# A change to a kernel

A Trainium2 kernel in raw Bass. Each change is traced through the code before it is run; then its result is given, and at the end why.

## The inputs

From the reference program:

~~~python
kernel_name = 'mk_gnn_resnorm_d1_gnn_r8_697fc6'
~~~

The reference program's inputs, by name, type and shape:

~~~text
x: float32 [6250, 256]
src: int32 [100000]
dst: int32 [100000]
L0_gnn_Wq: float32 [256, 256]
L0_gnn_bq: float32 [256]
L0_gnn_Wk: float32 [256, 256]
L0_gnn_bk: float32 [256]
L0_gnn_Wv: float32 [256, 256]
L0_gnn_bv: float32 [256]
L0_gnn_Wp: float32 [256, 256]
L0_gnn_bp: float32 [256]
L0_gnn_ln_g: float32 [256]
L0_gnn_ln_b: float32 [256]
L0_gnn_W1: float32 [1024, 256]
L0_gnn_b1: float32 [1024]
L0_gnn_W2: float32 [256, 1024]
L0_gnn_b2: float32 [256]
~~~

## The kernel

This version passes the check below.

~~~python
import concourse.bass as bass
from concourse import mybir
from contextlib import ExitStack
P = 128
NODES, EDGES, C, H = 6250, 100000, 256, 8
HD = C // H
HIDDEN = 4 * C
TILES_PER_BATCH = 4
BATCHES_PER_GROUP = 3
TPG = TILES_PER_BATCH * BATCHES_PER_GROUP
EDGE_TILES = -(-EDGES // P)
GROUPS = -(-EDGE_TILES // TPG)
GROUPS += GROUPS % 2
BATCHES = GROUPS * BATCHES_PER_GROUP
SLOTS = 2 * BATCHES_PER_GROUP
TURNS = GROUPS // 2
ACC = C + H
TB = 125
NODE_TILES = NODES // TB
SB_TILES = 2
SB = TB * SB_TILES
SUPERBLOCKS = NODE_TILES // SB_TILES
KC = C // P
FC = HIDDEN // P
CLIP = 10.0
SCALE = float(HD) ** -0.5
EPS = 1e-5
NEWTON = 4
ROOT_STEPS = 4 + 3 * NEWTON
ROOT_MAGIC = float(0x5F3759DF)
NO_NODE = 1 << 20
def gnn_program(nc, xT, x, w_qkvT, b_qkv, wpT, bp, ln_gb, w1T, b1, w2T, b2, edge_src, edge_dst, bases, out):
    f32, bf16, i32 = mybir.dt.float32, mybir.dt.bfloat16, mybir.dt.int32
    ALU, ACT, AX = mybir.AluOpType, mybir.ActivationFunctionType, mybir.AxisListType
    kv_dram = nc.dram_tensor("kv_rows", [NODES, 2 * C], f32).ap()
    q_dram = nc.dram_tensor("q_parts", [NODES + P, 3 * C], bf16).ap()
    agg_dram = nc.dram_tensor("agg_rows", [NODES + P, ACC], f32).ap()
    ctx = ExitStack()
    with ctx:
        def sb(name, shape, dt=f32):
            return ctx.enter_context(nc.sbuf_tensor(name, shape, dt))
        def sem(name):
            return ctx.enter_context(nc.semaphore(name))
        iota_row = sb("iota_row", [P, P])
        iota_col = sb("iota_col", [P, 1])
        ident = sb("ident", [P, P])
        zeros16 = sb("zeros16", [P, 3 * C], bf16)
        wqkv_sb = sb("wqkv_sb", [P, KC, 3 * C])
        bqkv_sb = sb("bqkv_sb", [P, 3 * C])
        wp_sb = sb("wp_sb", [P, KC, C])
        w1_sb = sb("w1_sb", [P, KC, HIDDEN])
        w2_sb = sb("w2_sb", [P, FC, C])
        bp_sb = sb("bp_sb", [P, C])
        b2_sb = sb("b2_sb", [P, C])
        lngb_sb = sb("lngb_sb", [P, KC, 2])
        b1_sb = sb("b1_sb", [P, FC])
        bases_sb = sb("bases_sb", [1, GROUPS], i32)
        xT_sb = sb("xT_sb", [P, 2, KC, TB])
        q_full = sb("q_full", [P, 2, C])
        q_rest = sb("q_rest", [P, 2, 2, C])
        q_out = sb("q_out", [P, 2, 3 * C], bf16)
        kv_out = sb("kv_out", [P, 2, 2 * C])
        src_sb = sb("src_sb", [P, 2, TPG], i32)
        dst_sb = sb("dst_sb", [P, 2, TPG + 2], i32)
        dloc = sb("dloc", [P, 2, TPG + 2])
        qwin = sb("qwin", [P, 2, 3 * C], bf16)
        kv = sb("kv", [P, SLOTS, TILES_PER_BATCH, 2 * C])
        onehot = sb("onehot", [P, SLOTS, TILES_PER_BATCH, P])
        onehotT = sb("onehotT", [P, 2, TILES_PER_BATCH * P], bf16)
        prod = sb("prod", [P, 2, TILES_PER_BATCH * C])
        score = sb("score", [P, 2, TILES_PER_BATCH * H])
        clipped = sb("clipped", [P, 2, TILES_PER_BATCH * H])
        ev = sb("ev", [P, BATCHES_PER_GROUP, TILES_PER_BATCH, ACC])
        carry_sel = sb("carry_sel", [P, 2, P])
        acc_sb = sb("acc_sb", [P, 2, ACC])
        agg_in = sb("agg_in", [P, 2, SB_TILES, ACC])
        x_in = sb("x_in", [P, 2, SB_TILES, C])
        den = sb("den", [P, 2, SB_TILES, H])
        rden = sb("rden", [P, 2, SB_TILES, H])
        wv = sb("wv", [P, SB_TILES, C])
        wvT = sb("wvT", [P, SB_TILES, KC, TB])
        x_bp = sb("x_bp", [P, 2, SB_TILES, C])
        x_b2 = sb("x_b2", [P, 2, SB_TILES, C])
        x2 = sb("x2", [P, 2, SB_TILES, C])
        xx = sb("xx", [P, 2, SB_TILES, C])
        hn = sb("hn", [P, SB_TILES, C])
        stats = sb("stats", [P, SB_TILES, 6])
        mv = sb("mv", [P, SB_TILES, 2])
        rstd = sb("rstd", [P, SB_TILES, 5])
        hT = sb("hT", [P, KC, SB])
        hidT = sb("hidT", [P, FC, SB])
        z = sb("z", [P, SB_TILES, C])
        zstats = sb("zstats", [P, SB_TILES, 6])
        zmv = sb("zmv", [P, SB_TILES, 2])
        zrstd = sb("zrstd", [P, SB_TILES, 5])
        y_out = sb("y_out", [P, 2, SB_TILES, C])
        bank = [ctx.enter_context(nc.psum_tensor(f"bank{i}", [P, 512], f32)) for i in range(4)]
        quad = ctx.enter_context(nc.psum_tensor("quad", [P, 4, 512], f32))
        s_w = sem("weights_in")
        s_w3 = sem("weights3_in")
        s_id = sem("ident_steps")
        s_const = sem("constants_ready")
        s_zero = sem("tails_zeroed")
        s_x = [sem(f"xT_in{t}") for t in range(2)]
        s_mm = sem("qkv_done")
        s_qfull = sem("q_biased")
        s_qhi = sem("q_hi_done")
        s_qr1 = sem("q_rest1_done")
        s_qmid = sem("q_mid_done")
        s_qr2 = sem("q_rest2_done")
        s_qlo = sem("q_lo_done")
        s_kvb = sem("kv_biased")
        s_qst = [sem(f"q_stored{t}") for t in range(2)]
        s_kvst = [sem(f"kv_stored{t}") for t in range(2)]
        s_src = [sem(f"src_in{t}") for t in range(2)]
        s_dst = [sem(f"dst_in{t}") for t in range(2)]
        s_qwin = [sem(f"qwin_in{t}") for t in range(2)]
        s_kv = [sem(f"kv_in{t}") for t in range(SLOTS)]
        s_dloc = sem("dloc_ready")
        s_csel = sem("carry_sel_ready")
        s_oh = sem("onehot_ready")
        s_ohT = sem("onehot_transposed")
        s_ohTc = sem("onehotT_copied")
        s_qe = sem("q_rows_ready")
        s_prod = sem("prod_ready")
        s_score = sem("score_ready")
        s_clip = sem("clipped_ready")
        s_exp = sem("exp_ready")
        s_ev = sem("weighted_ready")
        s_acc = sem("batch_summed")
        s_grp = sem("group_summed")
        s_accc = sem("sums_copied")
        s_aggst = sem("sums_stored")
        s3_in = [sem(f"node_rows_in{t}") for t in range(2)]
        s3_den = sem("den_guarded")
        s3_rden = sem("den_inverted")
        s3_wv = sem("wv_ready")
        s3_wvT = sem("wv_transposed")
        s3_wvTc = sem("wvT_copied")
        s3_xbp = sem("x_bp_ready")
        s3_xb2 = sem("x_b2_ready")
        s3_y = sem("y_ready")
        s3_x2 = sem("x2_ready")
        s3_xx = sem("xx_ready")
        s3_st = sem("stats_ready")
        s3_mv = sem("mv_ready")
        s3_rs = sem("rstd_ready")
        s3_hn = sem("hn_ready")
        s3_hTp = sem("h_transposed")
        s3_hT = sem("hT_copied")
        s3_f1 = sem("ffn1_done")
        s3_gelu = sem("gelu_done")
        s3_f2 = sem("ffn2_done")
        s3_z = sem("z_ready")
        s3_zst = sem("zstats_ready")
        s3_zmv = sem("zmv_ready")
        s3_zrs = sem("zrstd_ready")
        s3_out = sem("y_out_ready")
        s3_st_out = [sem(f"out_stored{t}") for t in range(2)]
        block = ctx.enter_context(nc.Block())
        s_gate_pool = sem("gate_pool")
        s_gate_dve = sem("gate_dve")
        def turns(eng, body, count):
            body(0)
            with eng.Fori(1, count - 1) as turn:
                body(turn)
            body(count - 1)
        def exists(n, count):
            return 0 <= n < count if isinstance(n, int) else True
        @block.sync
        def _(sp):
            sp.dma_start(wqkv_sb[:], w_qkvT.rearrange("(k p) n -> p k n", p=P)).then_inc(s_w, 16)
            sp.dma_start(bqkv_sb[:], b_qkv.broadcast_to([P, 3 * C])).then_inc(s_w, 16)
            def load_x(t, turn):
                if exists(turn - 1, NODE_TILES // 2):
                    sp.wait_ge(s_mm, 2 * turn + t - 1)
                sp.dma_start(xT_sb[:, t], xT[:, bass.ds((2 * turn + t) * TB, TB)]
                             .rearrange("(k p) n -> p k n", p=P)).then_inc(s_x[t], 16)
            def store_rows(t, turn):
                row = (2 * turn + t) * TB
                sp.wait_ge(s_qlo, 2 * turn + t + 1)
                sp.dma_start(q_dram[bass.ds(row, TB), :], q_out[0:TB, t]).then_inc(s_qst[t], 16)
                sp.wait_ge(s_kvb, 2 * turn + t + 1)
                sp.dma_start(kv_dram[bass.ds(row, TB), :], kv_out[0:TB, t]).then_inc(s_kvst[t], 16)
            n1 = NODE_TILES // 2
            load_x(0, 0)
            load_x(1, 0)
            sp.dma_start(wp_sb[:], wpT.rearrange("(k p) n -> p k n", p=P)).then_inc(s_w3, 16)
            sp.dma_start(w1_sb[:], w1T.rearrange("(k p) n -> p k n", p=P)).then_inc(s_w3, 16)
            sp.dma_start(w2_sb[:], w2T.rearrange("(k p) n -> p k n", p=P)).then_inc(s_w3, 16)
            sp.dma_start(bp_sb[:], bp.broadcast_to([P, C])).then_inc(s_w3, 16)
            sp.dma_start(b2_sb[:], b2.broadcast_to([P, C])).then_inc(s_w3, 16)
            sp.dma_start(lngb_sb[:], ln_gb).then_inc(s_w3, 16)
            sp.dma_start(b1_sb[:], b1).then_inc(s_w3, 16)
            with sp.Fori(1, n1) as turn:
                for t in range(2):
                    load_x(t, turn)
                for t in range(2):
                    store_rows(t, turn - 1)
            for t in range(2):
                store_rows(t, n1 - 1)
            sp.wait_ge(s_const, 1)
            sp.dma_start(q_dram[NODES:NODES + P, :], zeros16[:]).then_inc(s_zero, 16)
            sp.dma_start(bases_sb[:], bases).then_inc(s_zero, 16)
            sp.wait_ge(s_zero, 32)
            for t in range(2):
                sp.wait_ge(s_qst[t], 16 * n1)
            def load_group(g, t, turn):
                if exists(turn - 1, TURNS):
                    for b in range(BATCHES_PER_GROUP):
                        sp.wait_ge(s_kv[t * BATCHES_PER_GROUP + b], 64 * turn)
                sp.dma_start(src_sb[:, t], edge_src[bass.ds(g, 1), :, :].rearrange("g p n -> (g p) n"))\
                    .then_inc(s_src[t], 16)
                if exists(turn - 1, TURNS):
                    sp.wait_ge(s_dloc, g - 1)
                sp.dma_start(dst_sb[:, t], edge_dst[bass.ds(g, 1), :, :].rearrange("g p n -> (g p) n"))\
                    .then_inc(s_dst[t], 16)
                base = sp.value_load(bases_sb[0:1, bass.ds(g, 1)], min_val=0, max_val=NODES - 1)
                if exists(turn - 1, TURNS):
                    sp.wait_ge(s_qe, BATCHES_PER_GROUP * (g - 1))
                sp.dma_start(qwin[:, t], q_dram[bass.ds(base, P), :]).then_inc(s_qwin[t], 16)
            load_group(0, 0, 0)
            load_group(1, 1, 0)
            with sp.Fori(1, TURNS) as turn:
                for t in range(2):
                    load_group(2 * turn + t, t, turn)
            sp.wait_ge(s_aggst, 16 * GROUPS)
            def load_nodes(t, turn):
                s = 2 * turn + t
                if exists(turn - 1, 1 << 20):
                    sp.wait_ge(s3_wv, s - 1)
                    sp.wait_ge(s3_xb2, s - 1)
                rows = bass.ds(s * SB, SB)
                sp.dma_start(agg_in[0:TB, t], agg_dram[rows, :].rearrange("(a p) n -> p a n", p=TB))\
                    .then_inc(s3_in[t], 16)
                sp.dma_start(x_in[0:TB, t], x[rows, :].rearrange("(a p) n -> p a n", p=TB))\
                    .then_inc(s3_in[t], 16)
            def store_nodes(t, turn):
                s = 2 * turn + t
                sp.wait_ge(s3_out, s + 1)
                sp.dma_start(out[bass.ds(s * SB, SB), :].rearrange("(a p) n -> p a n", p=TB),
                             y_out[0:TB, t]).then_inc(s3_st_out[t], 16)
            load_nodes(0, 0)
            load_nodes(1, 0)
            n3 = SUPERBLOCKS // 2
            with sp.Fori(1, n3) as turn:
                for t in range(2):
                    load_nodes(t, turn)
                    store_nodes(t, turn - 1)
            load_nodes(0, n3)
            store_nodes(0, n3 - 1)
            store_nodes(1, n3 - 1)
            store_nodes(0, n3)
            sp.wait_ge(s3_st_out[0], 16 * (n3 + 1))
            sp.wait_ge(s3_st_out[1], 16 * n3)
        @block.gpsimd
        def _(pool):
            nc.gpsimd.memset(zeros16[:], 0.0).then_inc(s_const, 1)
            nc.gpsimd.iota(iota_row[:], [[1, P]], base=0, channel_multiplier=0,
                           allow_small_or_imprecise_dtypes=True).then_inc(s_const, 1)
            nc.gpsimd.iota(iota_col[:], [[0, 1]], base=0, channel_multiplier=1,
                           allow_small_or_imprecise_dtypes=True).then_inc(s_const, 1)
            nc.gpsimd.memset(ident[:], 0.0).then_inc(s_id, 1)
            nc.gpsimd.memset(carry_sel[:], 0.0).then_inc(s_const, 1)
            nc.gpsimd.memset(acc_sb[:], 0.0).then_inc(s_const, 1)
            pool.wait_ge(s_id, 1)
            nc.gpsimd.affine_select(out=ident[:], in_=ident[:], compare_op=ALU.not_equal, fill=1.0,
                                    base=0, pattern=[[-1, P]], channel_multiplier=1).then_inc(s_const, 1)
            def rest(t, turn):
                n = 2 * turn + t
                pool.wait_ge(s_qhi, n + 1)
                nc.gpsimd.tensor_tensor(q_rest[0:TB, t, 0], q_full[0:TB, t], q_out[0:TB, t, 0:C],
                                        ALU.subtract).then_inc(s_qr1, 1)
                pool.wait_ge(s_qmid, n + 1)
                nc.gpsimd.tensor_tensor(q_rest[0:TB, t, 1], q_rest[0:TB, t, 0], q_out[0:TB, t, C:2 * C],
                                        ALU.subtract).then_inc(s_qr2, 1)
            with pool.Fori(0, NODE_TILES // 2) as turn:
                for t in range(2):
                    rest(t, turn)
            for t in range(2):
                pool.wait_ge(s_kvst[t], 16 * (NODE_TILES // 2))
            def gather(turn):
                for slot in range(SLOTS):
                    t, b = divmod(slot, BATCHES_PER_GROUP)
                    if b == 0:
                        pool.wait_ge(s_src[t], 16 * (turn + 1))
                    if exists(turn - 1, TURNS):
                        pool.wait_ge(s_ev, SLOTS * turn + slot - SLOTS + 1)
                    pool.sem_inc(s_gate_pool, 1)
                    for i in range(TILES_PER_BATCH):
                        col = b * TILES_PER_BATCH + i
                        nc.gpsimd.indirect_dma_start(
                            out=kv[:, slot, i, :], out_offset=None, in_=kv_dram,
                            in_offset=bass.IndirectOffsetOnAxis(ap=src_sb[:, t, col:col + 1], axis=0),
                        ).then_inc(s_kv[slot], 16)
            turns(pool, gather, TURNS)
            def sums(t, turn):
                s = 2 * turn + t
                pool.wait_ge(s3_in[t], 32 * (turn + 1))
                if exists(turn - 1, 1 << 20):
                    pool.wait_ge(s3_x2, s - 1)
                for a in range(SB_TILES):
                    last = nc.gpsimd.tensor_tensor(x_bp[0:TB, t, a], x_in[0:TB, t, a], bp_sb[0:TB], ALU.add)
                last.then_inc(s3_xbp, 1)
                if exists(turn - 1, 1 << 20):
                    pool.wait_ge(s3_xx, s - 1)
                for a in range(SB_TILES):
                    last = nc.gpsimd.tensor_tensor(x_b2[0:TB, t, a], x_in[0:TB, t, a], b2_sb[0:TB], ALU.add)
                last.then_inc(s3_xb2, 1)
                pool.wait_ge(s3_x2, s + 1)
                pool.wait_ge(s3_xb2, s + 1)
                if exists(turn - 1, 1 << 20):
                    pool.wait_ge(s3_z, s - 1)
                nc.gpsimd.tensor_tensor(xx[0:TB, t], x2[0:TB, t], x_b2[0:TB, t], ALU.add).then_inc(s3_xx, 1)
            pool.wait_ge(s_w3, 16 * 7)
            for t in range(2):
                sums(t, 0)
            with pool.Fori(1, SUPERBLOCKS // 2) as turn:
                for t in range(2):
                    sums(t, turn)
            sums(0, SUPERBLOCKS // 2)
        @block.tensor
        def _(pe):
            def project(t, turn):
                n = 2 * turn + t
                pe.wait_ge(s_x[t], 16 * (turn + 1))
                if exists(turn - 1, NODE_TILES // 2):
                    pe.wait_ge(s_kvb, n - 1)
                for k in range(KC):
                    nc.tensor.matmul(bank[2 + t][0:TB, 0:C], xT_sb[:, t, k], wqkv_sb[:, k, 0:C],
                                     start=(k == 0), stop=(k == KC - 1))
                for k in range(KC):
                    last = nc.tensor.matmul(quad[0:TB, t, :], xT_sb[:, t, k], wqkv_sb[:, k, C:3 * C],
                                            start=(k == 0), stop=(k == KC - 1))
                last.then_inc(s_mm, 1)
            pe.wait_ge(s_w, 32)
            for t in range(2):
                project(t, 0)
            with pe.Fori(1, NODE_TILES // 2) as turn:
                for t in range(2):
                    project(t, turn)
            def transposes(n, slot, turn):
                pe.wait_ge(s_oh, n + 1)
                if exists(n - 2, BATCHES):
                    pe.wait_ge(s_ohTc, n - 1)
                for i in range(TILES_PER_BATCH):
                    last = nc.tensor.transpose(bank[slot % 2][:, i * P:(i + 1) * P],
                                               onehot[:, slot, i], ident[:])
                last.then_inc(s_ohT, 1)
            def q_rows(n, slot, turn):
                t, b = divmod(slot, BATCHES_PER_GROUP)
                if b == 0:
                    pe.wait_ge(s_qwin[t], 16 * (turn + 1))
                pe.wait_ge(s_ohTc, n + 1)
                if exists(n - 2, BATCHES):
                    pe.wait_ge(s_prod, n - 1)
                for i in range(TILES_PER_BATCH):
                    rows = quad[:, 2 * (slot % 2) + i // 2, (i % 2) * C:(i % 2 + 1) * C]
                    for part in range(3):
                        last = nc.tensor.matmul(rows, onehotT[:, slot % 2, i * P:(i + 1) * P],
                                                qwin[:, t, part * C:(part + 1) * C],
                                                start=(part == 0), stop=(part == 2))
                last.then_inc(s_qe, 1)
            def sums(n, slot, g):
                t, b = divmod(slot, BATCHES_PER_GROUP)
                pe.wait_ge(s_ev, n + 1)
                if b == 0 and exists(g - 2, GROUPS):
                    pe.wait_ge(s_accc, g - 1)
                for i in range(TILES_PER_BATCH):
                    last = nc.tensor.matmul(bank[2 + t][:, 0:ACC], onehot[:, slot, i], ev[:, b, i],
                                            start=(b == 0 and i == 0), stop=False)
                last.then_inc(s_acc, 1)
                if b == BATCHES_PER_GROUP - 1:
                    if exists(g - 1, GROUPS):
                        pe.wait_ge(s_accc, g)
                    pe.wait_ge(s_csel, g + 1)
                    nc.tensor.matmul(bank[2 + t][:, 0:ACC], carry_sel[:, t], acc_sb[:, 1 - t],
                                     start=False, stop=True).then_inc(s_grp, 1)
            def edges(turn):
                for slot in range(SLOTS):
                    n = SLOTS * turn + slot
                    if exists(n + 1, BATCHES):
                        transposes(n + 1, (slot + 1) % SLOTS, turn)
                    q_rows(n, slot, turn)
                    if exists(n - 2, BATCHES):
                        behind = 2 * turn + (slot - 2) // BATCHES_PER_GROUP
                        sums(n - 2, (slot - 2) % SLOTS, behind)
            pe.wait_ge(s_const, 6)
            pe.wait_ge(s_kvb, NODE_TILES)
            transposes(0, 0, 0)
            turns(pe, edges, TURNS)
            for n in (BATCHES - 2, BATCHES - 1):
                sums(n, n % SLOTS, n // BATCHES_PER_GROUP)
            pe.wait_ge(s_accc, GROUPS)
            pe.wait_ge(s_w3, 16 * 7)
            def transpose_wv(s, t):
                pe.wait_ge(s3_wv, s + 1)
                if exists(s - 1, SUPERBLOCKS):
                    pe.wait_ge(s3_wvTc, s)
                for a in range(SB_TILES):
                    for k in range(KC):
                        last = nc.tensor.transpose(bank[0][:, (a * KC + k) * TB:(a * KC + k + 1) * TB],
                                                   wv[0:TB, a, k * P:(k + 1) * P], ident[0:TB, 0:TB])
                last.then_inc(s3_wvT, 1)
            def project_out(s, t):
                pe.wait_ge(s3_wvTc, s + 1)
                if exists(s - 1, SUPERBLOCKS):
                    pe.wait_ge(s3_x2, s)
                for a in range(SB_TILES):
                    for k in range(KC):
                        last = nc.tensor.matmul(bank[1][0:TB, a * C:(a + 1) * C], wvT[:, a, k],
                                                wp_sb[:, k], start=(k == 0), stop=(k == KC - 1))
                last.then_inc(s3_y, 1)
            def transpose_h(s, t):
                pe.wait_ge(s3_hn, s + 1)
                if exists(s - 1, SUPERBLOCKS):
                    pe.wait_ge(s3_hT, s)
                for k in range(KC):
                    for a in range(SB_TILES):
                        last = nc.tensor.transpose(bank[2][:, k * SB + a * TB:k * SB + (a + 1) * TB],
                                                   hn[0:TB, a, k * P:(k + 1) * P], ident[0:TB, 0:TB])
                last.then_inc(s3_hTp, 1)
            def ffn1(s, t):
                pe.wait_ge(s3_hT, s + 1)
                for pair in range(FC // 2):
                    if pair >= 2 or exists(s - 1, SUPERBLOCKS):
                        pe.wait_ge(s3_gelu, (FC // 2) * s + pair - 1)
                    for j in range(2):
                        f = 2 * pair + j
                        for k in range(KC):
                            last = nc.tensor.matmul(quad[:, pair % 2, j * SB:(j + 1) * SB],
                                                    w1_sb[:, k, f * P:(f + 1) * P], hT[:, k],
                                                    start=(k == 0), stop=(k == KC - 1))
                    last.then_inc(s3_f1, 1)
            def ffn2(s, t, a):
                pe.wait_ge(s3_gelu, (FC // 2) * (s + 1))
                if a == 0 and exists(s - 2, SUPERBLOCKS):
                    pe.wait_ge(s3_z, s - 1)
                for f in range(FC):
                    last = nc.tensor.matmul(quad[0:TB, 2 + t, a * C:(a + 1) * C],
                                            hidT[:, f, a * TB:(a + 1) * TB], w2_sb[:, f],
                                            start=(f == 0), stop=(f == FC - 1))
                last.then_inc(s3_f2, 1)
            def superblock(s, t):
                ffn1(s, t)
                more = exists(s + 1, SUPERBLOCKS)
                if more:
                    transpose_wv(s + 1, 1 - t)
                ffn2(s, t, 0)
                if more:
                    project_out(s + 1, 1 - t)
                ffn2(s, t, 1)
                if more:
                    transpose_h(s + 1, 1 - t)
            transpose_wv(0, 0)
            project_out(0, 0)
            transpose_h(0, 0)
            superblock(0, 0)
            superblock(1, 1)
            with pe.Fori(1, SUPERBLOCKS // 2) as turn:
                for t in range(2):
                    superblock(2 * turn + t, t)
            superblock(SUPERBLOCKS - 1, 0)
        @block.scalar
        def _(act):
            def parts(t, turn):
                n = 2 * turn + t
                act.wait_ge(s_qfull, n + 1)
                if exists(turn - 1, NODE_TILES // 2):
                    act.wait_ge(s_qst[t], 16 * turn)
                    act.wait_ge(s_qr2, n - 1)
                nc.scalar.activation(q_out[0:TB, t, 0:C], q_full[0:TB, t], ACT.Copy).then_inc(s_qhi, 1)
                act.wait_ge(s_qr1, n + 1)
                nc.scalar.activation(q_out[0:TB, t, C:2 * C], q_rest[0:TB, t, 0], ACT.Copy).then_inc(s_qmid, 1)
                act.wait_ge(s_qr2, n + 1)
                nc.scalar.activation(q_out[0:TB, t, 2 * C:3 * C], q_rest[0:TB, t, 1], ACT.Copy)\
                    .then_inc(s_qlo, 1)
            for t in range(2):
                parts(t, 0)
            with act.Fori(1, NODE_TILES // 2) as turn:
                for t in range(2):
                    parts(t, turn)
            def copy_onehotT(n, slot):
                act.wait_ge(s_ohT, n + 1)
                if exists(n - 2, BATCHES):
                    act.wait_ge(s_qe, n - 1)
                nc.scalar.activation(onehotT[:, slot % 2], bank[slot % 2][:], ACT.Copy).then_inc(s_ohTc, 1)
            def exponent(n, slot):
                act.wait_ge(s_clip, n + 1)
                if exists(n - 3, BATCHES):
                    act.wait_ge(s_acc, n - 2)
                nc.scalar.activation(ev[:, slot % BATCHES_PER_GROUP, :, C:ACC],
                                     clipped[:, slot % 2].rearrange("p (i h) -> p i h", h=H),
                                     ACT.Exp, scale=SCALE).then_inc(s_exp, 1)
            def finish_group(g, t):
                act.wait_ge(s_grp, g + 1)
                if exists(g - 2, GROUPS):
                    act.wait_ge(s_aggst, 16 * (g - 1))
                nc.scalar.activation(acc_sb[:, t], bank[2 + t][:, 0:ACC], ACT.Copy).then_inc(s_accc, 1)
                base = act.value_load(bases_sb[0:1, bass.ds(g, 1)], min_val=0, max_val=NODES - 1)
                act.wait_ge(s_accc, g + 1)
                if exists(g - 1, GROUPS):
                    act.wait_ge(s_aggst, 16 * g)
                act.dma_start(agg_dram[bass.ds(base, P), :], acc_sb[:, t]).then_inc(s_aggst, 16)
            def edges(turn):
                for slot in range(SLOTS):
                    n = SLOTS * turn + slot
                    t, b = divmod(slot, BATCHES_PER_GROUP)
                    if exists(n + 1, BATCHES):
                        copy_onehotT(n + 1, (slot + 1) % SLOTS)
                    exponent(n, slot)
                    g = 2 * turn + t - 1
                    if b == BATCHES_PER_GROUP - 1 and exists(g, GROUPS):
                        finish_group(g, 1 - t)
            act.wait_ge(s_const, 6)
            act.wait_ge(s_zero, 32)
            copy_onehotT(0, 0)
            turns(act, edges, TURNS)
            finish_group(GROUPS - 1, (GROUPS - 1) % 2)
            act.wait_ge(s_w3, 16 * 7)
            def copy_wvT(s, t):
                act.wait_ge(s3_wvT, s + 1)
                if exists(s - 1, SUPERBLOCKS):
                    act.wait_ge(s3_y, s)
                nc.scalar.activation(wvT[:].rearrange("p a k n -> p (a k n)"),
                                     bank[0][:, 0:SB_TILES * C * TB // P], ACT.Copy).then_inc(s3_wvTc, 1)
            def copy_hT(s, t):
                act.wait_ge(s3_hTp, s + 1)
                if exists(s - 1, SUPERBLOCKS):
                    act.wait_ge(s3_f1, (FC // 2) * s)
                for k in range(KC):
                    last = nc.scalar.activation(hT[:, k], bank[2][:, k * SB:(k + 1) * SB], ACT.Identity,
                                                scale=lngb_sb[:, k, 0:1], bias=lngb_sb[:, k, 1:2])
                last.then_inc(s3_hT, 1)
            def gelu(s, t):
                for pair in range(FC // 2):
                    act.wait_ge(s3_f1, (FC // 2) * s + pair + 1)
                    if pair == 0 and exists(s - 1, SUPERBLOCKS):
                        act.wait_ge(s3_f2, 2 * s)
                    for j in range(2):
                        f = 2 * pair + j
                        last = nc.scalar.activation(hidT[:, f], quad[:, pair % 2, j * SB:(j + 1) * SB],
                                                    ACT.Gelu, bias=b1_sb[:, f:f + 1])
                    last.then_inc(s3_gelu, 1)
            def superblock(s, t):
                gelu(s, t)
                if exists(s + 1, SUPERBLOCKS):
                    copy_wvT(s + 1, 1 - t)
                    copy_hT(s + 1, 1 - t)
            copy_wvT(0, 0)
            copy_hT(0, 0)
            superblock(0, 0)
            superblock(1, 1)
            with act.Fori(1, SUPERBLOCKS // 2) as turn:
                for t in range(2):
                    superblock(2 * turn + t, t)
            superblock(SUPERBLOCKS - 1, 0)
        @block.vector
        def _(dve):
            def biases(t, turn):
                n = 2 * turn + t
                dve.wait_ge(s_mm, n + 1)
                if exists(turn - 1, NODE_TILES // 2):
                    dve.wait_ge(s_qr1, n - 1)
                nc.vector.tensor_tensor(q_full[0:TB, t], bank[2 + t][0:TB, 0:C], bqkv_sb[0:TB, 0:C],
                                        ALU.add).then_inc(s_qfull, 1)
                if exists(turn - 1, NODE_TILES // 2):
                    dve.wait_ge(s_kvst[t], 16 * turn)
                nc.vector.tensor_tensor(kv_out[0:TB, t], quad[0:TB, t, :], bqkv_sb[0:TB, C:3 * C],
                                        ALU.add).then_inc(s_kvb, 1)
            dve.wait_ge(s_w, 32)
            for t in range(2):
                biases(t, 0)
            with dve.Fori(1, NODE_TILES // 2) as turn:
                for t in range(2):
                    biases(t, turn)
            def locate(g, t, turn):
                dve.wait_ge(s_dst[t], 16 * (turn + 1))
                if exists(g - 2, GROUPS):
                    dve.wait_ge(s_oh, BATCHES_PER_GROUP * (g - 1))
                    dve.wait_ge(s_csel, g - 1)
                nc.vector.tensor_tensor(dloc[:, t], dst_sb[:, t],
                                        dst_sb[:, t, TPG:TPG + 1].broadcast_to([P, TPG + 2]),
                                        ALU.subtract).then_inc(s_dloc, 1)
            def select_carry(g, t):
                if exists(g - 2, GROUPS):
                    dve.wait_ge(s_grp, g - 1)
                dve.wait_ge(s_dloc, g + 1)
                nc.vector.tensor_scalar(carry_sel[:, t, 0:1], iota_col[:], dloc[:, t, TPG + 1:TPG + 2], 0.0,
                                        ALU.add, ALU.is_equal).then_inc(s_csel, 1)
            def onehots(n, slot, g, turn):
                t, b = divmod(slot, BATCHES_PER_GROUP)
                if b == 0:
                    locate(g, t, turn)
                    select_carry(g, t)
                if exists(n - SLOTS, BATCHES):
                    dve.wait_ge(s_acc, n - SLOTS + 1)
                cols = dloc[:, t, b * TILES_PER_BATCH:(b + 1) * TILES_PER_BATCH]
                nc.vector.tensor_tensor(onehot[:, slot],
                                        iota_row[:].unsqueeze(1).broadcast_to([P, TILES_PER_BATCH, P]),
                                        cols.unsqueeze(2).broadcast_to([P, TILES_PER_BATCH, P]),
                                        ALU.is_equal).then_inc(s_oh, 1)
            def products(n, slot, turn):
                dve.wait_ge(s_kv[slot], 64 * (turn + 1))
                dve.wait_ge(s_qe, n + 1)
                if exists(n - 2, BATCHES):
                    dve.wait_ge(s_score, n - 1)
                h = slot % 2
                nc.vector.tensor_tensor(prod[:, h].rearrange("p (i c) -> p i c", c=C), kv[:, slot, :, 0:C],
                                        quad[:, 2 * h:2 * h + 2, :].rearrange("p a (b c) -> p (a b) c", c=C),
                                        ALU.mult).then_inc(s_prod, 1)
            def scores(n, slot):
                dve.wait_ge(s_prod, n + 1)
                if exists(n - 2, BATCHES):
                    dve.wait_ge(s_clip, n - 1)
                nc.vector.tensor_reduce(score[:, slot % 2], prod[:, slot % 2].rearrange("p (h d) -> p h d", d=HD),
                                        AX.X, ALU.add).then_inc(s_score, 1)
            def clip(n, slot):
                dve.wait_ge(s_score, n + 1)
                if exists(n - 2, BATCHES):
                    dve.wait_ge(s_exp, n - 1)
                nc.vector.tensor_scalar(clipped[:, slot % 2], score[:, slot % 2], CLIP / SCALE, -CLIP / SCALE,
                                        ALU.min, ALU.max).then_inc(s_clip, 1)
            def weight(n, slot, turn):
                dve.wait_ge(s_exp, n + 1)
                b = slot % BATCHES_PER_GROUP
                shape = [P, TILES_PER_BATCH, H, HD]
                nc.vector.tensor_tensor(ev[:, b, :, 0:C].rearrange("p i (h d) -> p i h d", d=HD),
                                        kv[:, slot, :, C:2 * C].rearrange("p i (h d) -> p i h d", d=HD),
                                        ev[:, b, :, C:ACC].unsqueeze(3).broadcast_to(shape),
                                        ALU.mult).then_inc(s_ev, 1)
            def edges(turn):
                for slot in range(SLOTS):
                    n = SLOTS * turn + slot
                    products(n, slot, turn)
                    if exists(n - 1, BATCHES):
                        weight(n - 1, (slot - 1) % SLOTS, turn)
                    scores(n, slot)
                    if exists(n + 2, BATCHES):
                        ahead = (slot + 2) % SLOTS
                        onehots(n + 2, ahead, 2 * turn + (slot + 2) // BATCHES_PER_GROUP,
                                turn + (slot + 2) // SLOTS)
                    clip(n, slot)
            dve.wait_ge(s_const, 6)
            onehots(0, 0, 0, 0)
            onehots(1, 1, 0, 0)
            turns(dve, edges, TURNS)
            weight(BATCHES - 1, SLOTS - 1, TURNS - 1)
            def normalise(s, t, turn):
                dve.wait_ge(s3_in[t], 32 * (turn + 1))
                if exists(s - 2, SUPERBLOCKS):
                    dve.wait_ge(s3_rden, s - 1)
                nc.vector.tensor_scalar(den[0:TB, t], agg_in[0:TB, t, :, C:ACC], 1e-30, None, ALU.max)\
                    .then_inc(s3_den, 1)
                dve.wait_ge(s3_den, s + 1)
                if exists(s - 1, SUPERBLOCKS):
                    dve.wait_ge(s3_wv, s)
                nc.vector.reciprocal(rden[0:TB, t], den[0:TB, t]).then_inc(s3_rden, 1)
                dve.wait_ge(s3_rden, s + 1)
                if exists(s - 1, SUPERBLOCKS):
                    dve.wait_ge(s3_wvT, s)
                nc.vector.tensor_tensor(wv[0:TB].rearrange("p a (h d) -> p a h d", d=HD),
                                        agg_in[0:TB, t, :, 0:C].rearrange("p a (h d) -> p a h d", d=HD),
                                        rden[0:TB, t].unsqueeze(3).broadcast_to([TB, SB_TILES, H, HD]),
                                        ALU.mult).then_inc(s3_wv, 1)
            def residual(s, t):
                dve.wait_ge(s3_y, s + 1)
                dve.wait_ge(s3_xbp, s + 1)
                if exists(s - 2, SUPERBLOCKS):
                    dve.wait_ge(s3_xx, s - 1)
                nc.vector.tensor_tensor(x2[0:TB, t], bank[1][0:TB, 0:SB_TILES * C]
                                        .rearrange("p (a c) -> p a c", c=C), x_bp[0:TB, t],
                                        ALU.add).then_inc(s3_x2, 1)
            def inverse_root(s, var, r, s_rs):
                v, half, shifted, y, y2 = (r[0:TB, :, c:c + 1] for c in (1, 2, 3, 0, 4))
                steps = [0]
                def step(instruction):
                    instruction.then_inc(s_rs, 1)
                    steps[0] += 1
                    dve.wait_ge(s_rs, ROOT_STEPS * s + steps[0])
                step(nc.vector.tensor_scalar(v, var, EPS, None, ALU.add))
                nc.vector.tensor_scalar(half, v, -0.5, None, ALU.mult).then_inc(s_rs, 1)
                steps[0] += 1
                step(nc.vector.tensor_scalar(shifted.bitcast(i32), v.bitcast(i32), 1, None,
                                             ALU.logical_shift_right))
                step(nc.vector.tensor_scalar(y.bitcast(i32), shifted.bitcast(i32), -1.0, ROOT_MAGIC,
                                             ALU.mult, ALU.add))
                for _ in range(NEWTON):
                    step(nc.vector.tensor_tensor(y2, y, y, ALU.mult))
                    step(nc.vector.tensor_tensor(y2, y2, half, ALU.mult))
                    step(nc.vector.scalar_tensor_tensor(y, y2, 1.5, y, ALU.add, ALU.mult))
                assert steps[0] == ROOT_STEPS
            def layer_norm(s, src, dst, st, mvt, rs, s_in, s_st, s_mv, s_rs, s_out):
                dve.wait_ge(s_in, s + 1)
                if exists(s - 1, SUPERBLOCKS):
                    dve.wait_ge(s_mv, s)
                    dve.wait_ge(s_out, s)
                for a in range(SB_TILES):
                    last = nc.vector.bn_stats(st[0:TB, a], src[0:TB, a])
                last.then_inc(s_st, 1)
                dve.wait_ge(s_st, s + 1)
                dve.sem_inc(s_gate_dve, 1)
                for a in range(SB_TILES):
                    last = nc.vector.bn_aggr(mvt[0:TB, a], st[0:TB, a])
                last.then_inc(s_mv, 1)
                dve.wait_ge(s_mv, s + 1)
                inverse_root(s, mvt[0:TB, :, 1:2], rs, s_rs)
                for a in range(SB_TILES):
                    last = nc.vector.tensor_scalar(dst[0:TB, a], src[0:TB, a], mvt[0:TB, a, 0:1], rs[0:TB, a, 0:1],
                                                   ALU.subtract, ALU.mult)
                last.then_inc(s_out, 1)
            def front_norm(s, t):
                if exists(s - 1, SUPERBLOCKS):
                    dve.wait_ge(s3_hTp, s)
                layer_norm(s, x2[:, t], hn, stats, mv, rstd, s3_x2, s3_st, s3_mv, s3_rs, s3_hn)
            def finish(s, t, turn):
                dve.wait_ge(s3_f2, 2 * (s + 1))
                dve.wait_ge(s3_xx, s + 1)
                if exists(s - 1, SUPERBLOCKS):
                    dve.wait_ge(s3_out, s)
                nc.vector.tensor_tensor(z[0:TB], quad[0:TB, 2 + t, :].rearrange("p (a c) -> p a c", c=C),
                                        xx[0:TB, t], ALU.add).then_inc(s3_z, 1)
                if exists(s - 2, SUPERBLOCKS):
                    dve.wait_ge(s3_st_out[t], 16 * turn)
                layer_norm(s, z, y_out[:, t], zstats, zmv, zrstd, s3_z, s3_zst, s3_zmv, s3_zrs, s3_out)
            def superblock(s, t, turn):
                if exists(s + 1, SUPERBLOCKS):
                    normalise(s + 1, 1 - t, turn + t)
                    residual(s + 1, 1 - t)
                    front_norm(s + 1, 1 - t)
                finish(s, t, turn)
            normalise(0, 0, 0)
            residual(0, 0)
            front_norm(0, 0)
            superblock(0, 0, 0)
            superblock(1, 1, 0)
            with dve.Fori(1, SUPERBLOCKS // 2) as turn:
                for t in range(2):
                    superblock(2 * turn + t, t, turn)
            superblock(SUPERBLOCKS - 1, 0, SUPERBLOCKS // 2)
def kernel(**inputs):
    import numpy as np
    import concourse.bacc as bacc
    from concourse.bass_utils import run_bass_kernel_spmd
    p = "L0_gnn_"
    a = {k: np.asarray(v) for k, v in inputs.items()}
    x = a["x"]
    fill = GROUPS * TPG * P - EDGES
    src = np.concatenate([a["src"], np.zeros(fill, a["src"].dtype)])
    dst = np.concatenate([a["dst"], np.full(fill, NO_NODE, a["dst"].dtype)])
    def by_group(e):
        return np.ascontiguousarray(e.reshape(GROUPS, TPG, P).transpose(0, 2, 1))
    first = np.minimum(np.arange(GROUPS) * TPG * P, (EDGES - 1) // (TPG * P) * TPG * P)
    bases = np.concatenate([np.zeros(1, dst.dtype), dst[first[1:]]])
    before = np.concatenate([np.full(1, -NO_NODE, dst.dtype), bases[:-1]])
    columns = np.stack([bases, before], axis=1)
    edge_dst = np.concatenate([by_group(dst), np.broadcast_to(columns[:, None, :], (GROUPS, P, 2))], axis=2)
    arrays = {
        "xT": x.T, "x": x,
        "w_qkvT": np.concatenate([a[p + "Wq"], a[p + "Wk"], a[p + "Wv"]], axis=0).T,
        "b_qkv": np.concatenate([a[p + "bq"], a[p + "bk"], a[p + "bv"]])[None],
        "wpT": a[p + "Wp"].T, "bp": a[p + "bp"][None],
        "ln_gb": np.stack([a[p + "ln_g"], a[p + "ln_b"]], axis=1).reshape(KC, P, 2).transpose(1, 0, 2),
        "w1T": a[p + "W1"].T, "b1": a[p + "b1"].reshape(FC, P).T,
        "w2T": a[p + "W2"].T, "b2": a[p + "b2"][None],
        "edge_src": by_group(src), "edge_dst": edge_dst, "bases": bases[None],
    }
    nc = bacc.Bacc("TRN2", target_bir_lowering=False, num_devices=1)
    args = []
    arrays = {k: np.ascontiguousarray(v) for k, v in arrays.items()}
    for name, v in arrays.items():
        args.append(nc.dram_tensor(name, v.shape, mybir.dt.from_np(v.dtype), kind="ExternalInput").ap())
    args.append(nc.dram_tensor("out", (NODES, C), mybir.dt.float32, kind="ExternalOutput").ap())
    gnn_program(nc, *args)
    r = run_bass_kernel_spmd(nc, [arrays], core_ids=[0])
    return r.results[0]["out"]
~~~

## The check

Each version is built for the chip and then run in the instruction-level simulator with its race detector on. The run must end, and the outputs must be finite and agree with the reference within bounds. A version can fail by a data race, a semaphore race, a deadlock, NaN or inf, wrong values, a read of memory that it has not written, or a refusal by the build. The simulator fills memory that was never written with NaN and refuses most reads of bytes that still belong to an earlier tile.

## Change 1, to the kernel above

~~~diff
--- before.py
+++ after.py
@@ -14,6 +14,7 @@
 BATCHES = GROUPS * BATCHES_PER_GROUP
 SLOTS = 2 * BATCHES_PER_GROUP
 TURNS = GROUPS // 2
+AHEAD = BATCHES_PER_GROUP
 ACC = C + H
 TB = 125
 NODE_TILES = NODES // TB
@@ -592,7 +593,6 @@
                 t, b = divmod(slot, BATCHES_PER_GROUP)
                 if b == 0:
                     locate(g, t, turn)
-                    select_carry(g, t)
                 if exists(n - SLOTS, BATCHES):
                     dve.wait_ge(s_acc, n - SLOTS + 1)
                 cols = dloc[:, t, b * TILES_PER_BATCH:(b + 1) * TILES_PER_BATCH]
@@ -636,14 +636,17 @@
                     if exists(n - 1, BATCHES):
                         weight(n - 1, (slot - 1) % SLOTS, turn)
                     scores(n, slot)
-                    if exists(n + 2, BATCHES):
-                        ahead = (slot + 2) % SLOTS
-                        onehots(n + 2, ahead, 2 * turn + (slot + 2) // BATCHES_PER_GROUP,
-                                turn + (slot + 2) // SLOTS)
+                    if exists(n + AHEAD, BATCHES):
+                        onehots(n + AHEAD, (slot + AHEAD) % SLOTS,
+                                2 * turn + (slot + AHEAD) // BATCHES_PER_GROUP,
+                                turn + (slot + AHEAD) // SLOTS)
                     clip(n, slot)
+                    t, b = divmod(slot, BATCHES_PER_GROUP)
+                    if b == 1:
+                        select_carry(2 * turn + t, t)
             dve.wait_ge(s_const, 6)
-            onehots(0, 0, 0, 0)
-            onehots(1, 1, 0, 0)
+            for n in range(AHEAD):
+                onehots(n, n, 0, 0)
             turns(dve, edges, TURNS)
             weight(BATCHES - 1, SLOTS - 1, TURNS - 1)
             def normalise(s, t, turn):
~~~

### Trace

1. Hunks in order.
 - Constants: `AHEAD = BATCHES_PER_GROUP` is 3. No buffer is touched.
 - `onehots`: `select_carry(g, t)` leaves the `b == 0` branch. It touched `carry_sel`, `dloc[:, t, TPG+1]`, and the waits on `s_grp` and `s_dloc`, and it increments `s_csel`.
 - `edges` on the vector engine: the one-hot distance goes from 2 batches to `AHEAD` = 3, with matching slot, group and turn arguments. `select_carry(2 * turn + t, t)` now runs after `clip` when `b == 1`.
 - Prologue: three calls `onehots(n, n, 0, 0)` for n = 0, 1, 2 replace two calls.

2. Index arithmetic of the new distance. In turn 0, slot 0 gives n+3 = 3, slot 3, group 0 + 3//3 = 1 and turn 0, so `t` = 1. Slot 2 gives batch 5, group 1. Slot 3 gives batch 6, slot 0, group 6//3 = 2 and turn 0 + 6//6 = 1, so `locate(2, 0, 1)` waits for `s_dst[0]` at 32, which is its second load. Slot 5 gives batch 8, slot 2, group 2, turn 1. Every batch from 3 on is produced once, and the prologue covers 0, 1 and 2.

3. Last turns. EDGE_TILES = 782 and TPG = 12 give GROUPS = 66, so BATCHES = 198 and TURNS = 33. The register loop ends at turn 31, whose slot 5 is n = 191, so n+3 = 194 is in range. Turn 32 has n = 192 to 197: the condition n+3 < 198 admits slots 0 to 2 and refuses 3 to 5. The count of one-hots is exact.

4. Is a one-hot slot overwritten too early? `onehots(n+3)` waits `s_acc` at (n+3) - 6 + 1 = n-2, meaning batches 0 to n-3 are summed. The slot held batch n-3. The PE read it in `transposes(n-3)` and in `sums(n-3)`, both earlier than or at the `s_acc` increment, and the Trainium skill's page on TensorE states that matmuls complete in program order. The wait protects the slot.

5. Can that wait block for ever? At vector batch n, `sums(n-3)` lies in PE iteration n-1 and needs `s_ev` at n-2, which is `weight(n-3)`, issued in vector batch n-2. For n = 6 the wait is 4 sums, all dependent on weights 0 to 3, already issued. It cannot block on work behind itself.

6. Does `locate(g)` overwrite `dloc[:, t]` while group g-2 is still being used? It runs in batch 3(g-1). It waits `s_oh` at 3(g-1), so the one-hots of group g-2 are complete, and `s_csel` at g-1, so `select_carry(g-2)` is complete. That selection now sits in batch 3(g-2)+1. For g = 2, `locate` runs in batch 3 and `select_carry(0)` ran in batch 1. Both waits are satisfiable and cover the readers.

7. Does the load of `dst_sb` for group g arrive? For g = 2 the sync engine needs `s_kv[0..2]` at 64 and `s_dloc` at 1, then loads. Gathers 0 to 2 need nothing from later vector work, and `locate(0)` is in the prologue. For general g, `s_kv` for group g-2 was already required by `products` up to batch 3g-4, before batch 3(g-1). The earlier `qwin` load of group g-1 needs `s_qe` at 3(g-2), also past. No cycle forms.

8. Moved `select_carry(g)`, in batch 3g+1. It waits `s_grp` at g-1: the carry matmul of group g-2 is in PE iteration 3(g-2)+4 = 3g-2, earlier. It waits `s_dloc` at g+1, met by `locate(g)` in batch 3(g-1) or in the prologue. The PE needs `s_csel` at g+1 in iteration 3g+4, which is later than 3g+1. For g = 65 the selection is in batch 196, and the PE uses it in the tail. `carry_sel` keeps its order on both sides, and column 0 over the pool's memset is unchanged.

9. The removed call also carried waits; list them: `dve.wait_ge(s_grp, g - 1)` and `dve.wait_ge(s_dloc, g + 1)`. The first guarded only `carry_sel` and moved with it. The second stood between the write of `dloc` in `locate` and everything after it in `onehots`. Who else needs it?

10. The one-hot instruction reads `cols = dloc[:, t, b * TILES_PER_BATCH:(b + 1) * TILES_PER_BATCH]`. In the prologue, n = 0, the queue now runs: wait `s_dst[0]` at 16; `tensor_tensor(dloc[:, 0], ...)` with `.then_inc(s_dloc, 1)`; then, since `exists(-6, BATCHES)` is false, no wait; then `tensor_tensor(onehot[:, 0], ...)` reading `dloc[:, 0, 0:4]`. Write and read of the same bytes are adjacent vector instructions with no semaphore between them.

11. Is vector queue order enough? The Trainium skill's VectorE page says that the pipeline drain after an operation does not make a same-engine read after a write safe without a semaphore: stale reads were measured. That page also reports that one intervening vector instruction removed the effect, but here even that instruction, the old `tensor_scalar` of `select_carry`, is gone. The kernel's own code waits everywhere for such pairs, as in `dve.wait_ge(s_prod, n + 1)` in `scores`.

12. Does a later wait order it in steady state? For batch 6, `locate(2, 0, 1)` is followed by `dve.wait_ge(s_acc, 1)`, an old sum of batch 0 that says nothing about `s_dloc` at 3. The read of `dloc[:, 0, 0:4]` is again unordered. The same holds for every group. The prologue's `onehots(1)` and `onehots(2)` also read columns of that write with no wait on `s_dloc`; the first later wait on it is in `select_carry(0)` in batch 1.

13. Remaining places. `clip` followed by `select_carry` touches disjoint buffers. The three prologue one-hots write slots 0, 1 and 2, which are distinct. No shape, engine or memory rule changes, and no space is added.

14. Weighing. Distance, slot reuse, `carry_sel` order and progress all hold. The lost `s_dloc` wait leaves a read after write on `dloc` unordered from the very first one-hot, independent of schedule. Stale or NaN contents could follow from it, but the unordered pair itself is what a race detector meets first. The forecast is a data race on `dloc` between `locate` and the first `onehots` instruction.

Verdict before the run: it fails with a data race (chance of passing: 4 in 100).

### Result

The version failed with a data race.

~~~text
RaceCondition: Single-core race (core 0)
READ(dloc) without proper synchronization with prior op WRITE(dloc) which is DVE instruction #101, but this READ is only synchronized with DVE instructions through #100.
Prior Instruction I-2076 : DVE TensorTensor wait:S[dst_in0]>=16 out=[dt.float32@dloc_set:[[28, 128], [1, 14]]] in=[dt.int32@dst_sb_set:[[28, 128], [1, 14]], dt.int32@dst_sb_set+12:[[28, 128], [0, 14]]] op=AluOpType.subtract  update:S[dloc_ready]++1
Current Instruction I-2077 : DVE TensorTensor out=[dt.float32@onehot_set:[[3072, 128], [1, 512]]] in=[dt.float32@iota_row_set:[[128, 128], [0, 4], [1, 128]], dt.float32@dloc_set:[[28, 128], [1, 4], [0, 128]]] op=AluOpType.is_equal  update:S[onehot_ready]++1
~~~

## Trying a fix

Steps 9 to 12 found this fault. The message's WRITE, I-2076, DVE #101, is `locate(0, 0, 0)`, which raises `dloc_ready`; the READ, I-2077, is the prologue's `onehots(0, 0, 0, 0)`, synchronized only through #100. The wait at `g + 1` is missing.

~~~diff
--- before.py
+++ after.py
@@ -594,4 +594,5 @@
                 if b == 0:
                     locate(g, t, turn)
+                    dve.wait_ge(s_dloc, g + 1)
                 if exists(n - SLOTS, BATCHES):
                     dve.wait_ge(s_acc, n - SLOTS + 1)
~~~

The wait needs only the `locate` just issued, so it cannot block on later work, and it covers all three one-hots of the group. What remains is a hidden fault in the distance of 3 or the later `s_csel` increment; their counts and reuse waits hold, so passing is likely. Chance of passing: 93 in 100.

The patched version passed the check.

The run confirms that the added wait closes the race; the patched version was not run on a chip, and no run took the wait out for one group alone. The patch cures the fault. It adds the order that the read needs, because the one-hots of each group read what `locate` has just written. The distance of 3 and the new place of `select_carry` both stay. The code shows no other place to mend.

## Why change 1 failed

The deciding rule is in the Trainium skill's VectorE page: the drain does not make a same-engine read after a write safe without a semaphore. Before the change, the `dve.wait_ge(s_dloc, g + 1)` inside `select_carry(g, t)` stood between `locate` and the one-hots and protected their read as well. The same page reports a writer's last 32 or so bf16 columns read stale by the next instruction, a copy. The write here is only 14 columns wide and is read at once, so the one-hots could be wrong on a chip too, although this pair was not measured.

The trace in hindsight. Steps 9 to 12 decided it, and they hold: they listed the moved call's waits and found that the one on `s_dloc` guards the one-hot read as well. The patched version leaves the distance of 3 and the place of `select_carry` alone, so its pass supports steps 2 to 8 in the simulator. The later groups' race in step 12 follows from the code, but the message shows only the first pair.

To carry over. When a call is moved out of a Vector sequence, list every wait inside it and check whether instructions left behind relied on one, above all an adjacent Vector read of bytes just written.
